# A change to a kernel

A Trainium2 kernel in raw Bass. Each change is traced through the code before it is run; then its result is given, and at the end why.

## The inputs

From the reference program:

~~~python
kernel_name = 'mk_adaln_ffn_d1_seqx_r8_2f0212'
~~~

The reference program's inputs, by name, type and shape:

~~~text
x: float32 [128, 32, 512]
itok_B_78_3631: int32 [128]
L0_cond_log_dt: float32 [32]
L0_cond_C: float32 [32, 64, 2]
L0_cond_log_A_real: float32 [32, 64]
L0_cond_A_imag: float32 [32, 64]
L0_cond_D: float32 [32]
L0_ffn_gate_w: float32 [1376, 512]
L0_ffn_up_w: float32 [1376, 512]
L0_ffn_down_w: float32 [512, 1376]
L0_ffn_gate_w_scale: float32 []
L0_ffn_up_w_scale: float32 []
L0_ffn_down_w_scale: float32 []
L0_ffn_gate_in_scale: float32 []
L0_ffn_up_in_scale: float32 []
L0_ffn_down_in_scale: float32 []
~~~

## The kernel

This version passes the check below. Parts that the changes do not touch are left out, as marked.

~~~python
from contextlib import ExitStack
import math
import numpy as np
import concourse.bass as bass
from concourse import mybir
F32 = mybir.dt.float32
F32R = mybir.dt.float32r
BF16 = mybir.dt.bfloat16
I32 = mybir.dt.int32
ALU = mybir.AluOpType
ACT = mybir.ActivationFunctionType
P = 128
B, C, L = 128, 32, 512
N = 64
I = 1376
HB = 4
NBLK = C // HB
TOK = HB * B
LB = L // P
CH = -(-I // P)
TAIL = I - (CH - 1) * P
PAIRS = (CH + 1) // 2
KA, KB = 16, 32
ANGLE, DECAY, SIN, SIN_HALF = 13, 14, 3, 7
M = KB + KA
JC = C // 2
FIRST = 2
LATE = JC - FIRST
LEN0, UNIT, STEPS = M + 1, M + 1 + 4, M + 1 + 4 + KA
CONSTS = STEPS + M
PADK = P - 1
ROW = 640
K_GROUPS = [slice(0, FIRST), slice(FIRST, 6), slice(6, JC)]
WARM = (3, 14)
EARLY, MIDDLE = 2 * P, 5 * P
READ = 1
EMPTY = 2
UP20 = 2.0 ** 20
DOWN20 = 2.0 ** -20
FLOOR = 1.5 * 2.0 ** -6
TOP = 448.0 * 2.0 ** -20
MAGIC = 1.5 * 2.0 ** 23
LOG2E = 1.4426950408889634
# ... lines 44 to 46 left out
TURN = 6.283185
PI2_1 = 6.28125
PI2_2 = 2 * math.pi - PI2_1
PI_IN = 3.1415925
def width(c):
    return P if c < CH - 1 else TAIL
def pair_rows(e):
    return (P, 2) if e < PAIRS - 1 else (TAIL, 1)
def adaln_ffn_kernel(nc, xT, xn, params, scales, unit, stepped, wg_d, wu_d, wd_d, out):
    kpad = nc.dram_tensor("kpad_scratch", (C, ROW), F32, kind="Internal")
    toep_d = bass.AP(kpad, 0, [[HB * ROW, NBLK], [1, P], [ROW, HB], [1, L]])
    with ExitStack() as ctx:
        def sb(name, shape, dt=F32):
            return ctx.enter_context(nc.sbuf_tensor(name, shape, dt))
        def sem(name):
            return ctx.enter_context(nc.semaphore(name))
        def bank(name):
            return ctx.enter_context(nc.psum_tensor(name, [P, 512], F32))
        gate_ps = [bank(f"gate_ps{i}") for i in range(2)]
        up_ps = [bank(f"up_ps{i}") for i in range(2)]
        down_ps = [bank(f"down_ps{i}") for i in range(2)]
        y_ps = [bank(f"y_ps{i}") for i in range(2)]
# ... lines 69 to 76 left out
        mask = sb("mask", [P, LB, B])
        fac = sb("fac", [P, 10])
        R_GATE, R_UP, S_GATE, S_UP, S_DOWN, R_DOWN, T_UP, D_GATE, D_UP = range(9)
        sm = sb("sm", [P, 40, JC])
        zrow = sb("zrow", [C, P])
        toep = [sb(f"toep{i}", [P, HB, L]) for i in range(2)]
        xt = [sb(f"xt{i}", [P, HB, L]) for i in range(2)]
        res = [sb(f"res{i}", [P, HB, L]) for i in range(2)]
        ym = [sb(f"ym{i}", [P, L]) for i in range(2)]
        yv = [sb(f"yv{i}", [P, 2, L]) for i in range(2)]
# ... lines 87 to 93 left out
        hq = [sb(f"hq{i}", [P, CH, TOK], BF16) for i in range(2)]
        def inside(tile, lo, *shape):
            flat = tile[:].rearrange("p a b -> p (a b)")
            flat = flat if flat.dtype == F32 else flat.bitcast(F32)
            flat = flat[:, lo:lo + math.prod(shape)]
            if len(shape) == 3:
                return flat.rearrange("p (j t m) -> p j t m", t=shape[1], m=shape[2])
            return flat.rearrange("p (j m) -> p j m", m=shape[1])
        turns, whole = inside(res[0], 0, JC, M), inside(res[0], JC * M, JC, M)
        wave = inside(res[1], 0, JC, 2, M)
        dec = inside(hq[0], 0, JC, M)
# ... lines 105 to 113 left out
        xt_in = [sem(f"xt_in{i}") for i in range(2)]
# ... lines 115 to 117 left out
        xlast_in = sem("xlast_in")
        chain = sem("chain")
        zeros_set, zeros_in, k_stored = sem("zeros_set"), sem("zeros_in"), [sem(f"k_stored{i}") for i in range(len(K_GROUPS))]
        toep_first = [sem(f"toep_first{m}") for m in range(2 * HB)]
        unit_in, decay_ready, dec_ready = sem("unit_in"), sem("decay_ready"), sem("dec_ready")
        turned_ready, turned_copied, dec_arg_ready = sem("turned_ready"), sem("turned_copied"), sem("dec_arg_ready")
        angle_ready, sines_ready = sem("angle_ready"), sem("sines_ready")
        turns_ready, abs_turns_ready, wave_ready = sem("turns_ready"), sem("abs_turns_ready"), sem("wave_ready")
        g_ready, scales_ready, fac_ready = sem("g_ready"), sem("scales_ready"), sem("fac_ready")
        k_ready, k_copied = sem("k_ready"), sem("k_copied")
        gate_ready, up_ready, silu_done = sem("gate_ready"), sem("up_ready"), sem("silu_done")
        prod_done, abs_ready = sem("prod_done"), sem("abs_ready")
        t_done, hr_done, hq_ready = sem("t_done"), sem("hr_done"), sem("hq_ready")
        y_ready, ym_done, yscaled = sem("y_ready"), sem("ym_done"), sem("yscaled")
        yc_first = sem("yc_first")
        yt_done, yr_done, yq_ready = sem("yt_done"), sem("yr_done"), sem("yq_ready")
        down_ready, out_done, last_done = sem("down_ready"), sem("out_done"), sem("last_done")
        stored = sem("stored")
        def at_least(eng, s, v):
            if not (isinstance(v, int) and v <= 0):
                eng.wait_ge(s, v)
        def k_in_bank(i, half):
            js = K_GROUPS[i]
            bank, lo = (down_ps, gate_ps, down_ps)[i][half], (0, 0, 2 * KB)[i]
            return bank[0:KA, lo:lo + (js.stop - js.start) * KB].rearrange("p (j b) -> p j b", b=KB)
        def rows_of_k(i, half):
            return krow[:].rearrange("p (j f) b -> p j f b", f=2)[:, K_GROUPS[i], half]
        def late_half(part):
            return slice(FIRST + part * LATE // 2, FIRST + (part + 1) * LATE // 2)
        def arg_in_bank(part):
            return gate_ps[part][:, 0:LATE // 2 * M].rearrange("p (j m) -> p j m", m=M)
        def last_bank(t, cols):
            return gate_ps[0] if cols.start else (y_ps[0], y_ps[1], down_ps[0], down_ps[1])[t]
        block = ctx.enter_context(nc.Block())
        @block.sync
        def _(sp):
            sp.dma_start(prm[:], params).then_inc(params_in, 16)
            sp.dma_start(sl[:], scales).then_inc(scales_in, 16)
            sp.wait_ge(zeros_set, 1)
            sp.dma_start(bass.AP(kpad, 0, [[ROW, C], [1, PADK]]), zrow[:, 0:PADK]).then_inc(zeros_in, 16)
            sp.dma_start(one_by_one[:, 0], unit).then_inc(unit_in, 16)
            sp.dma_start(by_step, stepped).then_inc(unit_in, 16)
            def load_x_t(g, par):
                sp.dma_start(xt[par][:], xT[g]).then_inc(xt_in[par], 16)
            def load_toep(g, par):
                sp.dma_start(toep[par][:], toep_d[g]).then_inc(conv_in[par], 16)
            def copy_x(g, par):
                sp.dma_start(out[:, bass.ts(g, HB), :], xn[:, bass.ts(g, HB), :]).then_inc(copied[par], 16)
            load_x_t(0, 0)
            load_x_t(1, 1)
            def store_k(b):
                lo, n = 2 * K_GROUPS[b].start, 2 * (K_GROUPS[b].stop - K_GROUPS[b].start)
                sp.wait_ge(k_copied, 2 * (b + 1))
                sp.dma_start(bass.AP(kpad, lo * ROW + PADK, [[KB, KA], [ROW, n], [1, KB]]),
                             krow[:, lo:lo + n, :]).then_inc(k_stored[b], 16)
            store_k(0)
            sp.wait_ge(zeros_in, 16)
            sp.wait_ge(k_stored[0], 16)
            for h in range(HB):
                sp.dma_start(toep[0][:, h], toep_d[0, :, h]).then_inc(toep_first[h], 16)
            store_k(1)
            sp.wait_ge(k_stored[1], 16)
            for h in range(HB):
                sp.dma_start(toep[1][:, h], toep_d[1, :, h]).then_inc(toep_first[HB + h], 16)
            store_k(2)
            def next_conv(g, par):
                at_least(sp, y_ready, HB * (g - 1))
                load_x_t(g, par)
                load_toep(g, par)
            sp.wait_ge(y_ready, HB)
            load_x_t(2, 0)
            sp.wait_ge(k_stored[2], 16)
            load_toep(2, 0)
            copy_x(0, 0)
            next_conv(3, 1)
            copy_x(1, 1)
            with sp.Fori(0, (NBLK - 4) // 2) as j:
                for par in range(2):
                    at_least(sp, added[par], 16 * (j + 1))
                    copy_x(2 * j + 2 + par, par)
                    next_conv(2 * j + 4 + par, par)
            sp.wait_ge(added[0], 16 * (NBLK // 2 - 1))
            copy_x(NBLK - 2, 0)
            sp.wait_ge(y_ready, HB * (NBLK - 1))
            sp.dma_start(xt[0][:], xn[:, HB * (NBLK - 1):HB * NBLK, :]).then_inc(xlast_in, 16)
            for t, part, cols in LAST_PARTS:
                sp.wait_ge(last_done, t + part + 1)
                sp.dma_start(out[:, HB * (NBLK - 1) + t, cols], xt[0][:, t, cols]).then_inc(stored, 16)
            sp.wait_ge(stored, 16 * len(LAST_PARTS))
        @block.gpsimd
        def _(pool):
# ... lines 209 to 212 left out
            pool.dma_start(wu[:, :, 0:EARLY], wu_d[:, :, 0:EARLY]).then_inc(up_in, 16)
            pool.wait_ge(toep_first[HB - 1], 16)
            pool.dma_start(wg[:, :, EARLY:MIDDLE], wg_d[:, :, EARLY:MIDDLE]).then_inc(middle_in, 16)
            pool.dma_start(wu[:, :, EARLY:MIDDLE], wu_d[:, :, EARLY:MIDDLE]).then_inc(middle_in, 16)
            pool.dma_start(wg[:, :, MIDDLE:], wg_d[:, :, MIDDLE:]).then_inc(weights_in, 16)
            pool.dma_start(wu[:, :, MIDDLE:], wu_d[:, :, MIDDLE:]).then_inc(weights_in, 16)
            pool.wait_ge(toep_first[2 * HB - 1], 16)
            pool.dma_start(wd[:, 0:CH - 1, :],
                           wd_d[0:(CH - 1) * P, :].rearrange("(k p) n -> p k n", p=P)).then_inc(down_in, 16)
            pool.dma_start(wd[0:TAIL, CH - 1, :], wd_d[(CH - 1) * P:I, :]).then_inc(down_in, 16)
            def add_to_x(g, par, half):
                at_least(pool, out_done, EMPTY + HB * (g + 1))
                at_least(pool, copied[par], 16 * (half + 1))
                pool.dma_start(out[:, bass.ts(g, HB), :], res[par][:], accum_op=ALU.add).then_inc(added[par], 16)
# ... lines 227 to 235 left out
        def _(act):
            act.wait_ge(zeros_set, 1)
            nc.scalar.activation(sil[0][0:C, 0:1], zrow[:, 0:1], ACT.Exp)
            act.wait_ge(params_in, 16)
            act.wait_ge(decay_ready, 1)
            for j in range(FIRST):
                nc.scalar.activation(dec[:, j], cst[:, 0:M], ACT.Exp, scale=sm[:, DECAY, j:j + 1]).then_inc(dec_ready, 1)
            act.wait_ge(turned_ready, 1)
            nc.scalar.copy(decay_t[:, 0], y_ps[0][0:LATE, 0:P]).then_inc(turned_copied, 1)
            act.wait_ge(angle_ready, 1)
            nc.scalar.activation(sm[:, SIN, :], sm[:, ANGLE, :], ACT.Sin)
            nc.scalar.activation(sm[:, SIN_HALF, :], sm[:, ANGLE, :], ACT.Sin, scale=0.5).then_inc(sines_ready, 1)
            def waves(i):
                js = K_GROUPS[i]
                act.wait_ge(turns_ready, i + 1)
                nc.scalar.activation(whole[:, js], turns[:, js], ACT.Abs).then_inc(abs_turns_ready, 1)
                nc.scalar.activation(wave[:, js, 1], turns[:, js], ACT.Sin, scale=-TURN)
                act.wait_ge(abs_turns_ready, i + 1)
                nc.scalar.activation(wave[:, js, 0], whole[:, js], ACT.Sin, bias=cst[:, M:M + 1],
                                     scale=-TURN).then_inc(wave_ready, 1)
            def copy_k(i):
                for half in range(2):
                    act.wait_ge(k_ready, 2 * i + half + 1)
                    nc.scalar.copy(rows_of_k(i, half), k_in_bank(i, half)).then_inc(k_copied, 1)
            waves(0)
            for part in range(2):
                act.wait_ge(dec_arg_ready, part + 1)
                nc.scalar.activation(dec[:, late_half(part)], arg_in_bank(part), ACT.Exp).then_inc(dec_ready, 1)
            act.wait_ge(fac_ready, 1)
            nc.scalar.activation(sil[0][:, 0:1], fac[:, 0:1], ACT.Silu)
            copy_k(0)
            waves(1)
            waves(2)
            copy_k(1)
            def scale_y(g, h):
                m = HB * g + h
                q = h % 2
                at_least(act, ym_done, m + 1)
                at_least(act, yt_done, m - 1)
                nc.scalar.activation(yv[q][:, 0, :], ym[q][:], ACT.Copy, scale=fac[:, D_GATE:D_GATE + 1])
                nc.scalar.activation(yv[q][:, 1, :], ym[q][:], ACT.Copy, scale=fac[:, D_UP:D_UP + 1])
            def magnitude_y(g, h):
                m = HB * g + h
                q = h % 2
                at_least(act, yr_done, m - 1)
                gate = nc.scalar.activation(yc[q][:, 0, :], ym[q][:], ACT.Abs, scale=fac[:, R_GATE:R_GATE + 1])
                if isinstance(m, int) and m == 0:
                    gate.then_inc(yc_first, 1)
                nc.scalar.activation(yc[q][:, 1, :], ym[q][:], ACT.Abs,
                                     scale=fac[:, R_UP:R_UP + 1]).then_inc(yscaled, 1)
            def abs_prod(m, e, n):
                w, k = pair_rows(e)
                at_least(act, prod_done, n)
                at_least(act, hr_done, m - 1)
                nc.scalar.activation(hc[e % 2][0:w, 0:k], hv[e % 2][0:w, 0:k], ACT.Abs, scale=UP20).then_inc(abs_ready, 1)
            def down_scaled(g, par, half, t):
                if t == 0:
                    at_least(act, copied[par], 16 * (half + 1))
                at_least(act, down_ready, READ + HB * g + t + 1)
                nc.scalar.activation(res[par][:, t, :], down_ps[t % 2][:], ACT.Copy,
                                     scale=fac[:, S_DOWN:S_DOWN + 1]).then_inc(out_done, 1)
            def slots(g, par, half, first, ahead):
                for c in range(CH):
                    n = CH * g + c
                    b = (par + c) % 2
                    w = width(c)
                    at_least(act, gate_ready, n + 1)
                    at_least(act, prod_done, n - 1)
                    nc.scalar.activation(sil[b][0:w, :], gate_ps[b][0:w, :], ACT.Silu,
                                         scale=fac[0:w, S_GATE:S_GATE + 1]).then_inc(silu_done, 1)
                    if c in OUT_SLOTS[:-1] and not first:
                        down_scaled(g - 1, 1 - par, half, OUT_SLOTS.index(c))
                    if c == 1 and not first:
                        abs_prod(PAIRS * g - 1, PAIRS - 1, n - 1)
                    if c and c % 2 == 0:
                        abs_prod(PAIRS * g + c // 2 - 1, c // 2 - 1, n)
                    if ahead and c in MAGNITUDE_PLAN and not (first and MAGNITUDE_PLAN[c][1] == 0):
                        magnitude_y(g + 1, MAGNITUDE_PLAN[c][1])
                    if ahead and c in SCALE_PLAN and not (first and SCALE_PLAN[c][1] == 0):
                        scale_y(g + 1, SCALE_PLAN[c][1])
                    if c == OUT_SLOTS[-1] and not first:
                        down_scaled(g - 1, 1 - par, half, HB - 1)
            act.wait_ge(scales_ready, 1)
            for h in range(HB):
                if h:
                    scale_y(0, h)
                else:
                    act.wait_ge(ym_done, 1)
                magnitude_y(0, h)
            copy_k(2)
            scale_y(1, 0)
            magnitude_y(1, 0)
            slots(0, 0, None, True, 2)
            with act.Fori(0, (NBLK - 4) // 2) as j:
                slots(2 * j + 1, 1, j, False, 2)
                slots(2 * j + 2, 0, j, False, 2)
            slots(NBLK - 3, 1, NBLK // 2 - 2, False, 2)
# ... lines 333 to 336 left out
        def _(pe):
            pe.wait_ge(params_in, 16)
            def k_of(i):
                js = K_GROUPS[i]
                pe.wait_ge(g_ready, i + 1)
                for j in range(js.start, js.stop):
                    for t in range(2):
                        for half, rows in enumerate(halves):
                            nc.tensor.matmul(k_in_bank(i, half)[:, j - js.start], gk[rows, j, t],
                                             wave[rows, j, t, 0:KB], start=(j == js.start and t == 0), stop=False)
                for half in range(2):
                    row = slice(N * half, N * half + 1)
                    nc.tensor.matmul(k_in_bank(i, half)[:, :, 0], cst[row, UNIT:UNIT + KA], dsk[row, js],
                                     start=False, stop=True).then_inc(k_ready, 1)
            def warm(count):
                for n in range(count):
                    nc.tensor.matmul(y_ps[n % 2][:], wg[:, 0, 0:P], wg[:, 0:2, 0:EARLY], start=True, stop=True)
            pe.wait_ge(unit_in, 32)
            pe.wait_ge(decay_ready, 1)
            nc.tensor.matmul(y_ps[0][0:LATE, 0:P], sm[:, DECAY, FIRST:], one_by_one[:, 0], start=True,
                             stop=True).then_inc(turned_ready, 1)
            pe.wait_ge(turned_copied, 1)
            for part in range(2):
                js = slice(part * LATE // 2, (part + 1) * LATE // 2)
# ... lines 361 to 364 left out
            k_of(0)
            pe.wait_ge(gate_in, 16)
            warm(WARM[1])
            k_of(1)
            def conv(g, par, half, h, distances):
                m = HB * g + h
                if distances[0] == 0:
                    if isinstance(m, int) and m < 2 * HB:
                        pe.wait_ge(toep_first[m], 16)
                    elif h == 0:
                        at_least(pe, conv_in[par], 16 * half)
                    if h == 0:
                        at_least(pe, xt_in[par], 16 * (half + 1))
                    at_least(pe, ym_done, m - 1)
                for d in distances:
                    last = nc.tensor.matmul(y_ps[h % 2][:, d * P:L], toep[par][:, h, d * P:(d + 1) * P],
                                            xt[par][:, h, 0:L - d * P], start=(d == 0), stop=(d == 2))
                if d == 2:
                    last.then_inc(y_ready, 1)
            def down_part(g, par, c):
                for t, k in DOWN_ORDER[HB * c:HB * (c + 1)]:
                    w = width(k)
                    if t == 0:
                        at_least(pe, hq_ready, PAIRS * g + k // 2 + 1)
                    if k == 0:
                        at_least(pe, out_done, EMPTY + HB * g + t - 1)
                    mm = nc.tensor.matmul(down_ps[t % 2][:], hq[par][0:w, k, t * P:(t + 1) * P],
                                          wd[0:w, k, :], start=(k == 0), stop=(k == CH - 1))
                    if k == CH - 1:
                        mm.then_inc(down_ready, 1)
            def by_channel(h):
                pe.wait_ge(yq_ready, h + 1)
                cols = slice(h * B, (h + 1) * B)
                for c in range(2):
                    for ps, wt, version, ready in ((gate_ps, wg, 0, gate_ready), (up_ps, wu, 1, up_ready)):
                        for k in range(LB):
                            mm = nc.tensor.matmul(ps[c][:, cols], wt[:, k, c * P:(c + 1) * P],
                                                  yq[0][:, version, k, cols], start=(k == 0), stop=(k == LB - 1))
                        if h == HB - 1:
                            mm.then_inc(ready, 1)
            def beside(g, par, half, c, down, ahead):
                for step, h, distances in CONV_PLAN.get(c, ()):
                    if step <= ahead and (down or (step, h) != (1, 1)):
                        conv(g + step, (par + step) % 2, half + (1 if step == 2 else par), h, distances)
                if down:
                    down_part(g - 1, 1 - par, c)
            def slots(g, par, half, down, ahead):
                for c in range(CH):
                    n = CH * g + c
                    b = (par + c) % 2
                    w = width(c)
                    if not (isinstance(n, int) and n < 2):
                        if c * P == MIDDLE and not down:
                            pe.wait_ge(weights_in, 32)
                        at_least(pe, silu_done, n - 1)
                        at_least(pe, prod_done, n - 1)
                        for lo, hi in (((0, HB - 1), (HB - 1, HB)) if c == 0 else ((0, HB),)):
                            if c == 0 and hi == HB:
                                beside(g, par, half, c, down, ahead)
                            if c == 0:
                                at_least(pe, yq_ready, HB * g + hi)
                            cols = slice(lo * B, hi * B)
                            for ps, wt, version, ready in ((gate_ps, wg, 0, gate_ready), (up_ps, wu, 1, up_ready)):
                                for k in range(LB):
                                    mm = nc.tensor.matmul(ps[b][0:w, cols], wt[:, k, c * P:c * P + w],
                                                          yq[par][:, version, k, cols], start=(k == 0), stop=(k == LB - 1))
                                if hi == HB:
                                    mm.then_inc(ready, 1)
                    if c or not down:
                        beside(g, par, half, c, down, ahead)
            for h in range(HB):
                conv(0, 0, 0, h, [0, 1, 3, 2])
            k_of(2)
            pe.wait_ge(k_copied, 4)
            pe.wait_ge(up_in, 16)
            by_channel(0)
            conv(1, 1, 0, 0, [0, 1, 3, 2])
            by_channel(1)
            conv(1, 1, 0, 1, [0, 1, 3, 2])
            by_channel(2)
            by_channel(3)
            pe.wait_ge(middle_in, 32)
            slots(0, 0, 0, False, 2)
            pe.wait_ge(k_copied, 2 * len(K_GROUPS))
            pe.wait_ge(down_in, 32)
            with pe.Fori(0, (NBLK - 4) // 2) as j:
                slots(2 * j + 1, 1, j, True, 2)
                slots(2 * j + 2, 0, j + 1, True, 2)
            slots(NBLK - 3, 1, (NBLK - 3) // 2, True, 2)
            slots(NBLK - 2, 0, (NBLK - 2) // 2, True, 1)
            slots(NBLK - 1, 1, None, True, 0)
            full = slice(0, L)
            for t, chunks, cols in ((0, range(6), full), (1, range(6), full), (0, range(6, 8), full), (1, range(6, 8), full),
                                    (2, range(6), full), (0, range(8, CH), full), (1, range(8, CH), full),
                                    (2, range(6, CH), full), (3, range(CH), slice(0, L // 2)),
                                    (3, range(CH), slice(L // 2, L))):
                for k in chunks:
                    w = width(k)
                    if t == 0:
                        pe.wait_ge(hq_ready, PAIRS * (NBLK - 1) + k // 2 + 1)
                    if t >= 2 and k == 0:
                        pe.wait_ge(out_done, EMPTY + HB * (NBLK - 1) + t - 3)
                    mm = nc.tensor.matmul(last_bank(t, cols)[:, cols], hq[1][0:w, k, t * P:(t + 1) * P],
                                          wd[0:w, k, cols], start=(k == 0), stop=(k == CH - 1))
# ... lines 469 to 471 left out
        def _(dve):
            v = nc.vector
            done = [0]
            def did(ins):
                done[0] += 1
                ins.then_inc(chain, 1)
                return done[0]
            def after(tag):
                dve.wait_ge(chain, tag)
            def link(ins):
                after(did(ins))
            def s(i, n=1):
                return sm[:, i:i + n, :]
            def f(i):
                return fac[:, i:i + 1]
            def sc(i):
                return scl[:, i:i + 1]
            v.memset(fac[:], 0.0).then_inc(out_done, EMPTY)
            dve.wait_ge(params_in, 16)
            pr = prm[:, 0:5 * JC].rearrange("p (f h) -> p f h", f=5)
            ai, cc = pr[:, 2:3, :], pr[:, 3:5, :]
            dt, ar, decay = s(8), s(9), s(DECAY)
            thetas, kt, r = s(15, 3), s(0, 3), s(10, 3)
            x, kx, rx, qx, two_x, less = s(19), s(20), s(21), s(22), s(23), s(24)
            expm1, expx, norm, half = s(25), s(26), s(27), s(28)
            c_ai, c_ar, g = s(29, 2), s(31, 2), s(33, 2)
            gre, gim = s(33), s(34)
            sr, si, g_sr, g_si = s(35), s(36), s(29, 2), s(31, 2)
            def both(ap):
                return ap.broadcast_to([P, 2, JC])
            ex, ek, er, eq, two_k = pr[:, 0:2, :], s(0, 2), s(2, 2), s(4, 2), s(6, 2)
            e = did(v.tensor_scalar(ex, ex, -87.0, 88.0, ALU.max, ALU.min))
            v.tensor_tensor(c_ai, cc, both(ai), ALU.mult)
            after(e)
            e = did(v.tensor_scalar(ek, ex, LOG2E, MAGIC, ALU.mult, ALU.add))
# ... lines 507 to 515 left out
            e = did(v.tensor_scalar(eq, er, 1.0 / math.factorial(7), None, ALU.mult))
            dve.wait_ge(scales_in, 16)
            v.reciprocal(f(R_GATE), sc(0))
            after(e)
# ... lines 520 to 533 left out
            after(e)
            e = did(v.scalar_tensor_tensor(eq, eq, 1.0, er, ALU.add, ALU.mult))
            v.tensor_tensor(f(S_UP), f(T_UP), f(R_DOWN), ALU.mult)
            v.tensor_scalar(f(D_GATE), f(R_GATE), DOWN20, None, ALU.mult)
            after(e)
            e = did(v.scalar_tensor_tensor(s(8, 2), eq, 1.0, two_k, ALU.add, ALU.mult))
            v.tensor_scalar(f(D_UP), f(R_UP), DOWN20, None, ALU.mult).then_inc(fac_ready, 1)
            after(e)
            v.scalar_tensor_tensor(decay, ar, -1.0, dt, ALU.mult, ALU.mult).then_inc(decay_ready, 1)
            a = did(v.tensor_tensor(s(15), ai, dt, ALU.mult))
            v.tensor_tensor(s(16), ai, dt, ALU.mult)
            after(a)
            a = did(v.tensor_scalar(s(17), s(15), float(KB), None, ALU.mult))
            dve.wait_ge(decay_ready, 1)
            b = did(v.tensor_scalar(x, decay, -87.0, None, ALU.max))
            def in_steps(ap):
                return ap.rearrange("p j (t m) -> p j t m", m=KA)
            def tau_by_j(js):
                return r[:, :, js].rearrange("p t (j o) -> p j t o", o=1).broadcast_to([P, js.stop - js.start, 3, KA])
            def steps(js):
                table = cst[:, STEPS:CONSTS].rearrange("p (o t m) -> p o t m", o=1, m=KA)
                return table.broadcast_to([P, js.stop - js.start, 3, KA])
            after(a)
            a = did(v.tensor_scalar(kt, thetas, INV_2PI, MAGIC, ALU.mult, ALU.add))
            after(b)
            b = did(v.tensor_scalar(kx, x, LOG2E, MAGIC, ALU.mult, ALU.add))
            after(a)
            a = did(v.tensor_scalar(kt, kt, MAGIC, None, ALU.subtract))
            after(b)
            b = did(v.tensor_scalar(kx, kx, MAGIC, None, ALU.subtract))
            after(a)
            a = did(v.scalar_tensor_tensor(r, kt, -PI2_1, thetas, ALU.mult, ALU.add))
# ... lines 566 to 571 left out
            after(a)
            v.tensor_scalar(s(ANGLE), s(10), PI_IN, -PI_IN, ALU.min, ALU.max).then_inc(angle_ready, 1)
            js = K_GROUPS[0]
            a = did(v.tensor_tensor(in_steps(turns[:, js]), tau_by_j(js), steps(js), ALU.mult))
# ... lines 576 to 590 left out
            b = did(v.scalar_tensor_tensor(qx, qx, 1.0 / math.factorial(3), rx, ALU.add, ALU.mult))
            c = did(v.tensor_tensor(norm, norm, half, ALU.add))
            after(b)
            b = did(v.scalar_tensor_tensor(qx, qx, 1.0 / math.factorial(2), rx, ALU.add, ALU.mult))
            v.tensor_scalar(two_x.bitcast(I32), kx, 127.0, 2.0 ** 23, ALU.add, ALU.mult)
            after(b)
            b = did(v.scalar_tensor_tensor(qx, qx, 1.0, rx, ALU.add, ALU.mult))
            c = did(v.reciprocal(norm, norm))
            after(b)
            b = did(v.tensor_tensor(qx, qx, two_x, ALU.mult))
            v.tensor_scalar(less, two_x, -1.0, None, ALU.add)
            v.tensor_tensor(gre, s(30), s(31), ALU.subtract)
            c = did(v.tensor_tensor(gim, s(29), s(32), ALU.add))
            after(c)
            b = did(v.tensor_tensor(expm1, qx, less, ALU.add))
            dve.wait_ge(sines_ready, 1)
            a = did(v.scalar_tensor_tensor(sr, s(SIN_HALF), -2.0, s(SIN_HALF), ALU.mult, ALU.mult))
            after(b)
            b = did(v.tensor_scalar(expx, expm1, 1.0, None, ALU.add))
            c = did(v.tensor_tensor(g, g, both(norm), ALU.mult))
            after(b)
            a = did(v.tensor_tensor(sr, sr, expx, ALU.mult))
            b = did(v.tensor_tensor(si, s(SIN), expx, ALU.mult))
            after(a)
            a = did(v.tensor_tensor(sr, sr, expm1, ALU.add))
            after(b)
            b = did(v.tensor_tensor(g_si, g, both(si), ALU.mult))
            after(a)
            a = did(v.tensor_tensor(g_sr, g, both(sr), ALU.mult))
            after(a)
            v.tensor_tensor(s(38), s(29), s(32), ALU.add)
            a = did(v.tensor_tensor(s(39), s(31), s(30), ALU.subtract))
            def pair_by_j(ap, js, m):
                n = js.stop - js.start
                return ap[:, :, js].rearrange("p (o t) j -> p j t o", t=1).broadcast_to([P, n, 2, m])
            def g_of(i):
                js = K_GROUPS[i]
                n = js.stop - js.start
                dve.wait_ge(wave_ready, i + 1)
                dve.wait_ge(dec_ready, FIRST if i == 0 else FIRST + 2)
                after(a)
                w = did(v.tensor_tensor(wave[:, js], wave[:, js],
                                        dec[:, js].rearrange("p j (t m) -> p j t m", t=1).broadcast_to([P, n, 2, M]),
                                        ALU.mult))
                after(w)
                v.tensor_tensor(gu[:, js], wave[:, js, :, KB:], pair_by_j(s(38), js, KA), ALU.mult)
                w = did(v.tensor_tensor(gv[:, js], wave[:, js, :, KB:], pair_by_j(s(39), js, KA), ALU.mult))
                after(w)
                v.tensor_tensor(gk[:, js, 0], gu[:, js, 0], gv[:, js, 1], ALU.add)
                v.tensor_tensor(gk[:, js, 1], gv[:, js, 0], gu[:, js, 1], ALU.subtract).then_inc(g_ready, 1)
            g_of(0)
            js = K_GROUPS[1]
            w = did(v.tensor_tensor(in_steps(turns[:, js]), tau_by_j(js), steps(js), ALU.mult))
            last = did(v.tensor_copy(lenf[:], leni))
            after(w)
            w = did(v.tensor_scalar(whole[:, js], turns[:, js], MAGIC, MAGIC, ALU.add, ALU.subtract))
            after(last)
            v.tensor_scalar(mask[:, 0, :], lenf[:], cst[:, LEN0:LEN0 + 1], None, ALU.is_gt)
            after(w)
            v.tensor_tensor(turns[:, js], turns[:, js], whole[:, js], ALU.subtract).then_inc(turns_ready, 1)
            js = K_GROUPS[2]
            w = did(v.tensor_tensor(in_steps(turns[:, js]), tau_by_j(js), steps(js), ALU.mult))
            v.tensor_scalar(mask[:, 1, :], lenf[:], cst[:, LEN0 + 1:LEN0 + 2], None, ALU.is_gt)
            after(w)
            w = did(v.tensor_scalar(whole[:, js], turns[:, js], MAGIC, MAGIC, ALU.add, ALU.subtract))
            v.tensor_scalar(mask[:, 2, :], lenf[:], cst[:, LEN0 + 2:LEN0 + 3], None, ALU.is_gt)
            after(w)
            v.tensor_tensor(turns[:, js], turns[:, js], whole[:, js], ALU.subtract).then_inc(turns_ready, 1)
            v.tensor_scalar(mask[:, 3, :], lenf[:], cst[:, LEN0 + 3:LEN0 + 4], None, ALU.is_gt).then_inc(scales_ready, 1)
            g_of(1)
            g_of(2)
            dve.wait_ge(scales_ready, 1)
            def mask_y(g, h):
                m = HB * g + h
                q = h % 2
                at_least(dve, y_ready, m + 1)
                at_least(dve, yscaled, m - 1)
                v.tensor_tensor(ym[q][:], y_ps[q][:], mask[:].rearrange("p k b -> p (k b)"),
                                ALU.mult).then_inc(ym_done, 1)
            def sum_y(g, h):
                m = HB * g + h
                q = h % 2
                at_least(dve, yscaled, m + 1)
                v.scalar_tensor_tensor(yt[q][:], yc[q][:], FLOOR, yv[q][:], ALU.max, ALU.add).then_inc(yt_done, 1)
            def yq_of(par, h):
                return yq[par][:, :, :, h * B:(h + 1) * B].rearrange("p v k b -> p (v k) b")
            def round_y(g, par, h):
                m = HB * g + h
                q = h % 2
                at_least(dve, yt_done, m + 1)
                at_least(dve, up_ready, CH * (g - 1))
                v.scalar_tensor_tensor(yq_of(par, h), yc[q][:].rearrange("p v (k b) -> p (v k) b", k=LB), FLOOR,
                                       yt[q][:].rearrange("p v (k b) -> p (v k) b", k=LB), ALU.max, ALU.subtract,
                                       reverse1=True).then_inc(yr_done, 1)
            def clip_y(g, par, h):
                at_least(dve, yr_done, HB * g + h + 1)
                v.tensor_scalar(yq_of(par, h), yq_of(par, h), TOP, -TOP, ALU.min, ALU.max).then_inc(yq_ready, 1)
            def product(n, m, par, c):
                b, w = (par + c) % 2, width(c)
                at_least(dve, silu_done, n + 1)
                at_least(dve, up_ready, n + 1)
                if c % 2 == 0:
                    at_least(dve, t_done, m - 1)
                v.scalar_tensor_tensor(hv[c // 2 % 2][0:w, c % 2], up_ps[b][0:w, :], fac[0:w, S_UP:S_UP + 1],
                                       sil[b][0:w, :], ALU.mult, ALU.mult).then_inc(prod_done, 1)
            def rounded_sum(m, e):
                w, k = pair_rows(e)
                at_least(dve, abs_ready, m + 1)
                at_least(dve, hr_done, m - 1)
                v.scalar_tensor_tensor(ht[e % 2][0:w, 0:k], hc[e % 2][0:w, 0:k], FLOOR, hv[e % 2][0:w, 0:k],
                                       ALU.max, ALU.add).then_inc(t_done, 1)
            def rounded(m, g, par, e):
                w, k = pair_rows(e)
                at_least(dve, t_done, m + 1)
                if e == 0:
                    at_least(dve, down_ready, READ + HB * (g - 1))
                v.scalar_tensor_tensor(hq[par][0:w, 2 * e:2 * e + k, :], hc[e % 2][0:w, 0:k], FLOOR,
                                       ht[e % 2][0:w, 0:k], ALU.max, ALU.subtract, reverse1=True).then_inc(hr_done, 1)
            def clip(m, par, e):
                w, k = pair_rows(e)
                at_least(dve, hr_done, m + 1)
                part = hq[par][0:w, 2 * e:2 * e + k, :]
                v.tensor_scalar(part, part, TOP, -TOP, ALU.min, ALU.max).then_inc(hq_ready, 1)
            def residual(t, ps, part, cols):
                if t == 0:
                    dve.wait_ge(xlast_in, 16)
                dve.wait_ge(down_ready, READ + HB * (NBLK - 1) + t + part + 1)
                v.scalar_tensor_tensor(xt[0][:, t, cols], ps[:, cols], f(S_DOWN), xt[0][:, t, cols],
                                       ALU.mult, ALU.add).then_inc(last_done, 1)
            def left_over(g, par, c, before):
                last = PAIRS * g - 1
                if c == 0:
                    if PAIRS - 3 not in before.values():
                        rounded(last - 2, g - 1, 1 - par, PAIRS - 3)
                    rounded(last - 1, g - 1, 1 - par, PAIRS - 2)
                if c == 1:
                    clip(last - 2, 1 - par, PAIRS - 3)
                    clip(last - 1, 1 - par, PAIRS - 2)
                    rounded_sum(last, PAIRS - 1)
                    rounded(last, g - 1, 1 - par, PAIRS - 1)
                    clip(last, 1 - par, PAIRS - 1)
            def slots(g, par, ahead, before, plan):
                first = before is None
                for c in range(CH):
                    n = CH * g + c
                    m = PAIRS * g + c // 2
                    if first and c == 3:
                        rounded(m - 1, g, par, 0)
                    product(n, m, par, c)
                    if c == CH - 1 and c in plan:
                        rounded(PAIRS * g + plan[c], g, par, plan[c])
                    if c % 2 == 0 and 0 < c < CH - 1:
                        rounded_sum(m - 1, c // 2 - 1)
                    if first and c == 1:
                        round_y(1, 1, 0)
                        clip_y(1, 1, 0)
                    elif ahead and c in MASK_PLAN:
                        mask_y(g + 1, MASK_PLAN[c])
                    if c < 2 and not first:
                        left_over(g, par, c, before)
                    if c in plan and c < 9 and not (first and c == 3):
                        rounded(PAIRS * g + plan[c], g, par, plan[c])
                    if ahead and c in SUM_PLAN and not (first and c == 2):
                        sum_y(g + 1, SUM_PLAN[c])
                    if c - 1 in plan:
                        clip(PAIRS * g + plan[c - 1], par, plan[c - 1])
                    if ahead and c in ROUND_PLAN and not (first and c == 4):
                        round_y(g + 1, 1 - par, ROUND_PLAN[c])
                        clip_y(g + 1, 1 - par, ROUND_PLAN[c])
                    if c == 9 and c in plan:
                        rounded(PAIRS * g + plan[c], g, par, plan[c])
                    if c == CH - 1:
                        if ahead == 2:
                            mask_y(g + 2, 0)
                        if PAIRS - 3 not in plan.values():
                            clip(PAIRS * g + PAIRS - 4, par, PAIRS - 4)
                        rounded_sum(m - 1, PAIRS - 2)
            def sum_half(part):
                dve.wait_ge(yscaled if part else yc_first, 1)
                last = v.scalar_tensor_tensor(yt[0][:, part], yc[0][:, part], FLOOR, yv[0][:, part], ALU.max, ALU.add)
                if part:
                    last.then_inc(yt_done, 1)
            mask_y(0, 0)
            dve.wait_ge(ym_done, 1)
            v.tensor_scalar(yv[0][:, 0, :], ym[0][:], f(D_GATE), None, ALU.mult)
            link(v.tensor_scalar(yv[0][:, 1, :], ym[0][:], f(D_UP), None, ALU.mult))
            sum_half(0)
            mask_y(0, 1)
            sum_half(1)
            round_y(0, 0, 0)
            mask_y(0, 2)
            clip_y(0, 0, 0)
            sum_y(0, 1)
            round_y(0, 0, 1)
            mask_y(0, 3)
            clip_y(0, 0, 1)
            sum_y(0, 2)
# ... lines 788 to 793 left out
            sum_y(1, 0)
            dve.wait_ge(k_ready, 2 * len(K_GROUPS))
            slots(0, 0, 2, None, H_BEHIND)
            for stored_k in k_stored:
                dve.wait_ge(stored_k, 16)
            slots(1, 1, 2, H_BEHIND, H_BEHIND)
            slots(2, 0, 2, H_BEHIND, H_EVEN)
# ... lines 801 to 812 left out
CONV_PLAN = {
# ... lines 814 to 817 left out
MASK_PLAN = {0: 1, 3: 2, 5: 3}
SCALE_PLAN = {0: (1, 0), 1: (1, 1), 4: (1, 2), 6: (1, 3)}
MAGNITUDE_PLAN = {1: (1, 0), 2: (1, 1), 5: (1, 2), 7: (1, 3)}
SUM_PLAN = {2: 0, 3: 1, 6: 2, 8: 3}
ROUND_PLAN = {4: 0, 5: 1, 7: 2, 9: 3}
H_BEHIND = {3: 0, 7: 1, 10: 2}
H_EVEN = {3: 0, 7: 1, 9: 2, 10: 3}
H_LAST = {3: 0, 5: 1, 7: 2, 9: 3}
OUT_SLOTS = [5, 7, 9, 10]
DOWN_ORDER = [(t, k) for tiles, chunks in (((0, 1), range(6)), ((0, 1), range(6, CH)), ((2, 3), range(CH)))
              for t in tiles for k in chunks]
LAST_PARTS = [(0, 0, slice(0, L)), (1, 0, slice(0, L)), (2, 0, slice(0, L)),
              (HB - 1, 0, slice(0, L // 2)), (HB - 1, 1, slice(L // 2, L))]
def trig_constants():
    t = np.zeros((P, CONSTS), np.float32)
    t[:, 0:KB] = np.arange(KB)
    t[:, KB:M] = KB * np.arange(KA)
    t[:, M] = math.pi / 2
    t[:, LEN0:UNIT] = np.arange(P)[:, None] + P * np.arange(LB)[None, :]
    t[:, STEPS:] = np.concatenate([np.arange(KB), np.arange(KA)]) / (2 * math.pi)
    t[0, UNIT] = t[N, UNIT] = 1.0
    return t
def kernel(**inputs):
# ... lines 841 to 844 left out
    xt = x.transpose(1, 2, 0).reshape(NBLK, HB, LB, P, B)[:, :, :, ::-1, :]
    xt = xt.transpose(0, 3, 1, 2, 4).reshape(NBLK, P, HB, L)
    def by_channel(z):
        return z.reshape(JC, 2, N).transpose(1, 2, 0).reshape(P, JC)
# ... lines 849 to 858 left out
    def by_k(w):
        return w.T.reshape(LB, P, I).transpose(1, 0, 2)
# ... lines 861 to 866 left out
    args = [nc.dram_tensor(k, z.shape, mybir.dt.from_np(z.dtype), kind="ExternalInput").ap() for k, z in arrays.items()]
    args.append(nc.dram_tensor("out", (B, C, L), F32, kind="ExternalOutput").ap())
# ... lines 869 to 872 left out
~~~

## The check

Each version is built for the chip and then run in the instruction-level simulator with its race detector on. The run must end, and the outputs must be finite and agree with the reference within bounds. A version can fail by a data race, a semaphore race, a deadlock, NaN or inf, wrong values, a read of memory that it has not written, or a refusal by the build. The simulator fills memory that was never written with NaN and refuses most reads of bytes that still belong to an earlier tile. The race detector takes semaphore waits and drains, with what follows from them, as order. Queue order serves between TensorE's matmuls and transposes, except in the row-tile case below; on another engine it does not order a compute instruction's write after an earlier compute instruction's read, whatever the distance. It also counts as data races, when nothing orders them, two engines on one PSUM bank and 32-partition quadrant, reads included; two matmuls from different row tiles of one tiling mode into one bank and quadrant; and two Pool instructions in which different Q7 cores both read or both write the same 16 partitions, the cores being counted from each operand's start partition. A wait on an engine's compute instruction covers its earlier compute instructions. Most reads of SBUF or PSUM bytes last written under another tensor's name are refused, padding included.

## Change 1, to the kernel above

~~~diff
--- before.py
+++ after.py
@@ -31,7 +31,7 @@
 PADK = P - 1
 ROW = 640
 K_GROUPS = [slice(0, FIRST), slice(FIRST, 6), slice(6, JC)]
-WARM = (3, 14)
+WARM = (2, 14)
 EARLY, MIDDLE = 2 * P, 5 * P
 READ = 1
 EMPTY = 2
@@ -125,11 +125,12 @@
         turns_ready, abs_turns_ready, wave_ready = sem("turns_ready"), sem("abs_turns_ready"), sem("wave_ready")
         g_ready, scales_ready, fac_ready = sem("g_ready"), sem("scales_ready"), sem("fac_ready")
         k_ready, k_copied = sem("k_ready"), sem("k_copied")
+        k_first = sem("k_first")
         gate_ready, up_ready, silu_done = sem("gate_ready"), sem("up_ready"), sem("silu_done")
         prod_done, abs_ready = sem("prod_done"), sem("abs_ready")
         t_done, hr_done, hq_ready = sem("t_done"), sem("hr_done"), sem("hq_ready")
         y_ready, ym_done, yscaled = sem("y_ready"), sem("ym_done"), sem("yscaled")
-        yc_first = sem("yc_first")
+        yc_first, y_first, ym_first, yv_first = sem("yc_first"), sem("y_first"), sem("ym_first"), sem("yv_first")
         yt_done, yr_done, yq_ready = sem("yt_done"), sem("yr_done"), sem("yq_ready")
         down_ready, out_done, last_done = sem("down_ready"), sem("out_done"), sem("last_done")
         stored = sem("stored")
@@ -146,6 +147,8 @@
             return slice(FIRST + part * LATE // 2, FIRST + (part + 1) * LATE // 2)
         def arg_in_bank(part):
             return gate_ps[part][:, 0:LATE // 2 * M].rearrange("p (j m) -> p j m", m=M)
+        def first_bank(half):
+            return up_ps[0] if half else y_ps[0]
         def last_bank(t, cols):
             return gate_ps[0] if cols.start else (y_ps[0], y_ps[1], down_ps[0], down_ps[1])[t]
         block = ctx.enter_context(nc.Block())
@@ -167,7 +170,10 @@
             load_x_t(1, 1)
             def store_k(b):
                 lo, n = 2 * K_GROUPS[b].start, 2 * (K_GROUPS[b].stop - K_GROUPS[b].start)
-                sp.wait_ge(k_copied, 2 * (b + 1))
+                if b:
+                    sp.wait_ge(k_copied, 2 * b)
+                else:
+                    sp.wait_ge(k_first, 2)
                 sp.dma_start(bass.AP(kpad, lo * ROW + PADK, [[KB, KA], [ROW, n], [1, KB]]),
                              krow[:, lo:lo + n, :]).then_inc(k_stored[b], 16)
             store_k(0)
@@ -263,7 +269,6 @@
                 nc.scalar.activation(dec[:, late_half(part)], arg_in_bank(part), ACT.Exp).then_inc(dec_ready, 1)
             act.wait_ge(fac_ready, 1)
             nc.scalar.activation(sil[0][:, 0:1], fac[:, 0:1], ACT.Silu)
-            copy_k(0)
             waves(1)
             waves(2)
             copy_k(1)
@@ -320,6 +325,12 @@
                 if h:
                     scale_y(0, h)
                 else:
+                    cols = slice(0, L // 2)
+                    act.wait_ge(ym_first, 1)
+                    nc.scalar.activation(yv[0][:, 0, cols], ym[0][:, cols], ACT.Copy,
+                                         scale=fac[:, D_GATE:D_GATE + 1]).then_inc(yv_first, 1)
+                    nc.scalar.activation(yv[0][:, 1, cols], ym[0][:, cols], ACT.Copy,
+                                         scale=fac[:, D_UP:D_UP + 1]).then_inc(yv_first, 1)
                     act.wait_ge(ym_done, 1)
                 magnitude_y(0, h)
             copy_k(2)
@@ -432,10 +443,20 @@
                                     mm.then_inc(ready, 1)
                     if c or not down:
                         beside(g, par, half, c, down, ahead)
-            for h in range(HB):
+            pe.wait_ge(toep_first[0], 16)
+            pe.wait_ge(xt_in[0], 16)
+            for half, hi in enumerate((L // 2, L)):
+                lo = half * L // 2
+                for d in range(hi // P):
+                    out_lo = max(lo, d * P)
+                    last = nc.tensor.matmul(first_bank(half)[:, out_lo:hi], toep[0][:, 0, d * P:(d + 1) * P],
+                                            xt[0][:, 0, out_lo - d * P:hi - d * P], start=(d == 0),
+                                            stop=(d == hi // P - 1))
+                last.then_inc(y_ready if half else y_first, 1)
+            for h in range(1, HB):
                 conv(0, 0, 0, h, [0, 1, 3, 2])
             k_of(2)
-            pe.wait_ge(k_copied, 4)
+            pe.wait_ge(k_copied, 2)
             pe.wait_ge(up_in, 16)
             by_channel(0)
             conv(1, 1, 0, 0, [0, 1, 3, 2])
@@ -445,7 +466,7 @@
             by_channel(3)
             pe.wait_ge(middle_in, 32)
             slots(0, 0, 0, False, 2)
-            pe.wait_ge(k_copied, 2 * len(K_GROUPS))
+            pe.wait_ge(k_copied, 2 * (len(K_GROUPS) - 1))
             pe.wait_ge(down_in, 32)
             with pe.Fori(0, (NBLK - 4) // 2) as j:
                 slots(2 * j + 1, 1, j, True, 2)
@@ -492,8 +513,8 @@
             ai, cc = pr[:, 2:3, :], pr[:, 3:5, :]
             dt, ar, decay = s(8), s(9), s(DECAY)
             thetas, kt, r = s(15, 3), s(0, 3), s(10, 3)
-            x, kx, rx, qx, two_x, less = s(19), s(20), s(21), s(22), s(23), s(24)
-            expm1, expx, norm, half = s(25), s(26), s(27), s(28)
+            x, kx, rx, qx, two_x = s(19), s(20), s(21), s(22), s(23)
+            expm1, norm, half = s(25), s(27), s(28)
             c_ai, c_ar, g = s(29, 2), s(31, 2), s(33, 2)
             gre, gim = s(33), s(34)
             sr, si, g_sr, g_si = s(35), s(36), s(29, 2), s(31, 2)
@@ -540,8 +561,7 @@
             v.tensor_scalar(f(D_UP), f(R_UP), DOWN20, None, ALU.mult).then_inc(fac_ready, 1)
             after(e)
             v.scalar_tensor_tensor(decay, ar, -1.0, dt, ALU.mult, ALU.mult).then_inc(decay_ready, 1)
-            a = did(v.tensor_tensor(s(15), ai, dt, ALU.mult))
-            v.tensor_tensor(s(16), ai, dt, ALU.mult)
+            a = did(v.tensor_tensor(s(15, 2), both(ai), both(dt), ALU.mult))
             after(a)
             a = did(v.tensor_scalar(s(17), s(15), float(KB), None, ALU.mult))
             dve.wait_ge(decay_ready, 1)
@@ -553,6 +573,14 @@
             def steps(js):
                 table = cst[:, STEPS:CONSTS].rearrange("p (o t m) -> p o t m", o=1, m=KA)
                 return table.broadcast_to([P, js.stop - js.start, 3, KA])
+            def decayed(i):
+                js = K_GROUPS[i]
+                n = js.stop - js.start
+                dve.wait_ge(wave_ready, i + 1)
+                dve.wait_ge(dec_ready, FIRST if i == 0 else FIRST + 2)
+                return did(v.tensor_tensor(wave[:, js], wave[:, js],
+                                           dec[:, js].rearrange("p j (t m) -> p j t m", t=1).broadcast_to([P, n, 2, M]),
+                                           ALU.mult))
             after(a)
             a = did(v.tensor_scalar(kt, thetas, INV_2PI, MAGIC, ALU.mult, ALU.add))
             after(b)
@@ -598,19 +626,17 @@
             c = did(v.reciprocal(norm, norm))
             after(b)
             b = did(v.tensor_tensor(qx, qx, two_x, ALU.mult))
-            v.tensor_scalar(less, two_x, -1.0, None, ALU.add)
             v.tensor_tensor(gre, s(30), s(31), ALU.subtract)
             c = did(v.tensor_tensor(gim, s(29), s(32), ALU.add))
             after(c)
-            b = did(v.tensor_tensor(expm1, qx, less, ALU.add))
+            b = did(v.scalar_tensor_tensor(expm1, two_x, -1.0, qx, ALU.add, ALU.add))
             dve.wait_ge(sines_ready, 1)
             a = did(v.scalar_tensor_tensor(sr, s(SIN_HALF), -2.0, s(SIN_HALF), ALU.mult, ALU.mult))
-            after(b)
-            b = did(v.tensor_scalar(expx, expm1, 1.0, None, ALU.add))
             c = did(v.tensor_tensor(g, g, both(norm), ALU.mult))
-            after(b)
-            a = did(v.tensor_tensor(sr, sr, expx, ALU.mult))
-            b = did(v.tensor_tensor(si, s(SIN), expx, ALU.mult))
+            after(a)
+            a = did(v.scalar_tensor_tensor(sr, expm1, 1.0, sr, ALU.add, ALU.mult))
+            b = did(v.scalar_tensor_tensor(si, expm1, 1.0, s(SIN), ALU.add, ALU.mult))
+            damped = [decayed(0)]
             after(a)
             a = did(v.tensor_tensor(sr, sr, expm1, ALU.add))
             after(b)
@@ -625,13 +651,8 @@
                 return ap[:, :, js].rearrange("p (o t) j -> p j t o", t=1).broadcast_to([P, n, 2, m])
             def g_of(i):
                 js = K_GROUPS[i]
-                n = js.stop - js.start
-                dve.wait_ge(wave_ready, i + 1)
-                dve.wait_ge(dec_ready, FIRST if i == 0 else FIRST + 2)
+                w = damped[0] if i == 0 else decayed(i)
                 after(a)
-                w = did(v.tensor_tensor(wave[:, js], wave[:, js],
-                                        dec[:, js].rearrange("p j (t m) -> p j t m", t=1).broadcast_to([P, n, 2, M]),
-                                        ALU.mult))
                 after(w)
                 v.tensor_tensor(gu[:, js], wave[:, js, :, KB:], pair_by_j(s(38), js, KA), ALU.mult)
                 w = did(v.tensor_tensor(gv[:, js], wave[:, js, :, KB:], pair_by_j(s(39), js, KA), ALU.mult))
@@ -644,6 +665,9 @@
             last = did(v.tensor_copy(lenf[:], leni))
             after(w)
             w = did(v.tensor_scalar(whole[:, js], turns[:, js], MAGIC, MAGIC, ALU.add, ALU.subtract))
+            for half in range(2):
+                dve.wait_ge(k_ready, half + 1)
+                v.tensor_copy(rows_of_k(0, half), k_in_bank(0, half)).then_inc(k_first, 1)
             after(last)
             v.tensor_scalar(mask[:, 0, :], lenf[:], cst[:, LEN0:LEN0 + 1], None, ALU.is_gt)
             after(w)
@@ -766,14 +790,23 @@
                             clip(PAIRS * g + PAIRS - 4, par, PAIRS - 4)
                         rounded_sum(m - 1, PAIRS - 2)
             def sum_half(part):
+                dve.wait_ge(yv_first, part + 1)
                 dve.wait_ge(yscaled if part else yc_first, 1)
                 last = v.scalar_tensor_tensor(yt[0][:, part], yc[0][:, part], FLOOR, yv[0][:, part], ALU.max, ALU.add)
                 if part:
                     last.then_inc(yt_done, 1)
-            mask_y(0, 0)
-            dve.wait_ge(ym_done, 1)
-            v.tensor_scalar(yv[0][:, 0, :], ym[0][:], f(D_GATE), None, ALU.mult)
-            link(v.tensor_scalar(yv[0][:, 1, :], ym[0][:], f(D_UP), None, ALU.mult))
+            for half, computed in enumerate((y_first, y_ready)):
+                cols = slice(half * L // 2, (half + 1) * L // 2)
+                dve.wait_ge(computed, 1)
+                masked = v.tensor_tensor(ym[0][:, cols], first_bank(half)[:, cols],
+                                         mask[:].rearrange("p k b -> p (k b)")[:, cols], ALU.mult)
+                if half:
+                    masked.then_inc(ym_done, 1)
+                    dve.wait_ge(ym_done, 1)
+                    v.tensor_scalar(yv[0][:, 0, cols], ym[0][:, cols], f(D_GATE), None, ALU.mult)
+                    link(v.tensor_scalar(yv[0][:, 1, cols], ym[0][:, cols], f(D_UP), None, ALU.mult))
+                else:
+                    masked.then_inc(ym_first, 1)
             sum_half(0)
             mask_y(0, 1)
             sum_half(1)
~~~

### Trace

1. The hunks, in order.
- `WARM` 3→2: warm matmuls into `y_ps`.
- New semaphores `k_first`, `y_first`, `ym_first`, `yv_first`.
- `first_bank`: `y_ps[0]` or `up_ps[0]`.
- `store_k`: waits `k_first` 2 for b=0, else `k_copied` 2b.
- ACT: `copy_k(0)` goes; half-column `yv[0]` copies are added at h=0.
- PE: conv 0 is split into two halves; the `k_copied` thresholds go 4→2 and 6→4.
- DVE: `less` and `expx` go, `s(15,2)` is written at once, `decayed` is a helper, and group 0 is damped earlier.
- DVE: group 0 of K is copied `down_ps`→`krow`; the first mask and scale are split.

2. Split conv, shapes. Half 0: lo=0, hi=256. d=0 writes 0:256 from xt 0:256 with start; d=1 writes 128:256 from xt 0:128. Half 1: lo=256, hi=512. d=0 writes 256:512 from 256:512; d=1 writes 256:512 from 128:384; d=2 writes 256:512 from 0:256; d=3 writes 384:512 from 0:128. Each agrees with `d * P:L` from `0:L - d * P`, cut at 256. The start matmul covers every column of its half, so later ones accumulate. The sums are complete.

3. Inputs of that conv: `pe.wait_ge(toep_first[0], 16)` and `pe.wait_ge(xt_in[0], 16)` replace the waits inside `conv`. h=1..3 still wait for `toep_first[m]`, and the xt wait stands earlier on the queue.

4. Does a bank collide? DVE reads `y_ps[0]` after `y_first` 1 while PE writes `up_ps[0]`: separate banks. DVE reads `up_ps[0]` after `y_ready` 1 while PE writes `y_ps[1]`. h=2 writes `y_ps[0]` only after `ym_done` 1, which the second mask instruction raises, and that covers the first mask too. `up_ps[0]` is next written by `by_channel(0)`, behind `yq_ready` 1, later on DVE than both reads. Earlier, ACT's read of `y_ps[0]` is closed by `pe.wait_ge(turned_copied, 1)`.

5. Counts: `y_ready` gets 1 from half 1 and 3 from h=1..3, so 4 = HB as before. `ym_done` gets one for m=0. `yv_first` gets two, both from ACT in order. SP's `y_ready >= HB` before loading xt[0] still covers all four convs.

6. `yv[0]`. ACT writes columns 0:256 after `ym_first`; DVE writes 256:512 after `ym_done`. The bytes are disjoint, and ACT reads only `ym[0]` 0:256 while DVE writes 256:512. `sum_half(0)` reads row 0 whole: ACT's part by `yv_first` 1, DVE's by `link`, yc by `yc_first`. `sum_half(1)` needs `yv_first` 2 and `yscaled` 1, and waits for both. Could ACT overwrite `yv[0]` early at h=2? `scale_y(0,2)` waits `yt_done` 1, raised by `sum_half(1)`. Could `mask_y(0,2)` overwrite `ym[0]` under ACT? It waits `yscaled` 1, later on ACT than both new copies.

7. Cycle test here: ACT waits `ym_first`, then `ym_done` 1; DVE raises both before waiting for `yv_first`. PE half 1 waits for nothing from DVE. No cycle.

8. K group 0 on DVE. `k_in_bank(0, half)` is `down_ps[half][0:16, 0:64]` as [16,2,32]; `rows_of_k(0, half)` has the same shape, partition start 0, fp32. PSUM to SBUF on VectorE is legal. The final matmul of half 1 writes `down_ps[1]` while DVE may read `down_ps[0]`: separate banks. Who writes these banks next? `k_of(2)`, after `g_ready` 3, raised by `g_of(2)`, later on DVE than the copies. That closes the write after read.

9. Does the new `dve.wait_ge(k_ready, ...)` deadlock? `k_of(0)` needs `g_ready` 1, raised in `g_of(0)`, before the copies. PE's printed earlier waits are for `unit_in`, `decay_ready` and `turned_copied`; lines 361 to 364 are left out. ACT reaches `waves(0)` without any later DVE result. With ACT's wait dropped, `waves(1)` still waits `turns_ready` 2 and writes group 1 only.

10. Renumbered counts: `copy_k(1)` makes `k_copied` 2, `copy_k(2)` makes 4. `store_k(1)` waits 2 and `store_k(2)` waits 4. `store_k(0)` waits `k_first` 2, both from DVE. PE waits 2 before `by_channel(0)` writes `gate_ps`, read by `copy_k(1)`. It waits 4 before the down projection writes `down_ps`, read by `copy_k(2)`. Each new number matches its reader.

11. `decayed(0)` early: needs `wave_ready` 1 and `dec_ready` 2. The old `g_of(0)` needed the same, and no printed line between the two places raises `turns_ready`, so its cause lies earlier. ACT gets there through `angle_ready`, already issued. `after(a)` and `after(w)` then order the gu and gv products; for groups 1 and 2, `decayed(i)` does not use `a`.

12. Is DVE's chain order enough without the removed `after(b)`? The Trainium skill's VectorE page says the DRAIN does not make a same-engine read after write safe, so each wait counts. `expm1` (tag b) is issued before `sr` (tag a); the new `after(a)` waits for the higher tag and covers both. `g * norm` stands behind `after(c)`, which covers `reciprocal` and gre/gim. `two_x` and `qx` are covered before `expm1`. `s(SIN)` is ACT's, closed by `sines_ready` on the later ACT instruction. `si` (b) is waited before `g_si`, the third `sr` before `g_sr`, and that one before `s(38)`.

13. Values: (two_x − 1) + qx equals the old sum; (expm1 + 1) times sr or SIN equals the product with `expx`. `both(ai)` times `both(dt)` gives s(15) and s(16) the same product, and [P,2,JC] shapes match. `less` and `expx` have no remaining printed reader.

14. `krow`, gu, gv and gk are declared in left-out lines, so aliasing cannot be ruled out in print. New ACT writes to `yv[0]` come after `ym_first`, no earlier in dependence than the DVE writes they replace. `WARM[0]` at 2 still writes only `y_ps`; its use sits in left-out lines.

15. Forecast: no fault is met. The riskiest new access is DVE's read of `down_ps` for K group 0, closed by `pe.wait_ge(g_ready, i + 1)` before `k_of(2)`. Next is the half of conv 0 in `up_ps[0]`, closed by `pe.wait_ge(yq_ready, h + 1)`. The remaining doubt is the left-out lines.

Verdict before the run: it passes the check (chance of passing: 87 in 100).

### Result

The version passed the check. It also gave the right result on a Trainium2 chip.

## Why change 1 passed

A near version read memory that it had not written, or went out of bounds:

~~~text
RuntimeError: Attempt to read data for sbuf tensor yv0 (id: 24) accessed memory that's partially uninitialized
~~~

From that version to this one:

~~~diff
--- before.py
+++ after.py
@@ -804,8 +804,8 @@
                     masked.then_inc(ym_done, 1)
                     dve.wait_ge(ym_done, 1)
+                    v.tensor_scalar(yv[0][:, 0, cols], ym[0][:, cols], f(D_GATE), None, ALU.mult)
+                    link(v.tensor_scalar(yv[0][:, 1, cols], ym[0][:, cols], f(D_UP), None, ALU.mult))
                 else:
                     masked.then_inc(ym_first, 1)
-                    v.tensor_scalar(yv[0][:, 0, cols], ym[0][:, cols], f(D_GATE), None, ALU.mult)
-                    link(v.tensor_scalar(yv[0][:, 1, cols], ym[0][:, cols], f(D_UP), None, ALU.mult))
             sum_half(0)
             mask_y(0, 1)
~~~

The place most easily broken is the split of `yv[0]`, which `sum_half` reads at full width. ACT writes only its first 256 columns, with `cols = slice(0, L // 2)` and a `then_inc(yv_first, 1)` per row. The other 256 belong to DVE: under `if half:`, `cols` is 256:512, and the two `tensor_scalar` writes of `yv[0]` stand there, after `dve.wait_ge(ym_done, 1)` and closed by `link`. `sum_half` adds `dve.wait_ge(yv_first, part + 1)`, so both writers are covered.

The near version put those two DVE writes under `else:`, where `cols` is 0:256. ACT and DVE then both wrote the lower half, and nobody wrote 256:512 before `sum_half(0)` read row 0. The message names `yv0` as "partially uninitialized"; it does not name the reader, likely that read. The deciding rule, that a version can fail by a read of memory that it has not written, as the near one did here, comes from the check's text and the message. On a chip the near version is not run.

The other half of the split holds too. The upper sums go to `up_ps[0]`, so PE can write them while DVE reads `y_ps[0]`, and `by_channel(0)` reuses `up_ps[0]` only behind `yq_ready` 1.

The trace in hindsight. The forecast was right. Step 6 decided it: ACT's columns 0:256 and DVE's 256:512 together fill each row, and `sum_half` waits for both.

Step 9 is false in "PE's printed earlier waits are for `unit_in`, `decay_ready` and `turned_copied`": `pe.wait_ge(params_in, 16)` is printed as well, which harms nothing. Step 14 is false in "no earlier in dependence than the DVE writes they replace": the old writes waited for `ym_done` 1, after the whole mask, while ACT's follow `ym_first`, after the lower half only.

Steps 9, 11 and 14 leaned on left-out lines: PE's waits, the first `turns_ready` increment, and the tile declarations. The pass settles those doubts for this version.

To carry over. When a tile's write is split by columns between two engines, check that the column ranges in each branch add up to everything the first full-width read takes, and that this read waits for both writers.
